# A change to a kernel

A Trainium2 kernel in raw Bass. Each change is traced through the code before it is run; then its result is given, and at the end why.

## The inputs

From the reference program:

~~~python
kernel_name = 'mk_xattn_seq_d2_seqx_r8_8b004c'
~~~

The reference program's inputs, by name, type and shape:

~~~text
x: float32 [4, 256, 160]
ctx_2048: float32 [4, 1601, 256]
fside_Bx4x4_0: float32 [4, 4, 4]
fside_S_0: float32 [256]
L0_xattn_w_q: float32 [160, 160]
L0_xattn_w_k: float32 [256, 160]
L0_xattn_w_v: float32 [256, 160]
L0_xattn_w_k_ip: float32 [256, 160]
L0_xattn_w_v_ip: float32 [256, 160]
L0_xattn_w_out: float32 [160, 160]
L0_xattn_b_out: float32 [160]
L1_xattn_W_q: float32 [160, 160]
L1_xattn_W_k: float32 [256, 160]
L1_xattn_W_v: float32 [256, 160]
L1_xattn_W_k_ip: float32 [256, 160]
L1_xattn_W_v_ip: float32 [256, 160]
L1_xattn_W_out: float32 [160, 160]
L1_xattn_b_out: float32 [160]
~~~

## The kernel

This version passes the check below. Parts that the changes do not touch are left out, as marked.

~~~python
from contextlib import ExitStack
import numpy as np
import concourse.bass as bass
from concourse import mybir
F32 = mybir.dt.float32
BF16 = mybir.dt.bfloat16
F16 = mybir.dt.float16
U32 = mybir.dt.uint32
ALU = mybir.AluOpType
ACT = mybir.ActivationFunctionType
AX = mybir.AxisListType
P = 128
B, S, D, C = 4, 256, 160, 256
H, DH = 20, 8
TOK = 1601
IP = (8, 4)
TXT = (TOK - IP[0], TOK - IP[1])
NT = (TOK + P - 1) // P
NPAD = NT * P
NK = 1600
PAIRS = H // 2
G = B * PAIRS
NH = S // P
U = B * NH
# ... lines 25 to 38 left out
def build(nc, x, ctx_in, bbox, spatial, w, consts, out):
    top = ExitStack()
    with top:
        def sbuf(name, shape, dt, stack=top):
            return stack.enter_context(nc.sbuf_tensor(name, shape, dt))
        KS = [nc.dram_tensor(f"k_parts_{l}", [H, B, 3, DH, NK], BF16).ap() for l in range(2)]
        QS = [nc.dram_tensor(f"q_parts_{l}", [H, 6, DH, B, S], BF16).ap() for l in range(2)]
        VS = [nc.dram_tensor("v_cols_0", [PAIRS, B, P, NT, 2 * VW[0]], F32).ap(),
              nc.dram_tensor("v_cols_1", [PAIRS, B, P, 2 * NT * 2 * VW[1]], F16).ap()]
        ps_x = top.enter_context(nc.psum_tensor("ps_x", [P, 2, 512], F32))
        ps_y = top.enter_context(nc.psum_tensor("ps_y", [P, 2, 512], F32))
        ps_t = top.enter_context(nc.psum_tensor("ps_t", [P, 2, 512], F32))
        ps_v = top.enter_context(nc.psum_tensor("ps_v", [P, 512], F32))
        ps_n = top.enter_context(nc.psum_tensor("ps_n", [P, 512], F32))
        banks = [ps_x[:, 0], ps_x[:, 1], ps_y[:, 0], ps_y[:, 1], ps_t[:, 0], ps_t[:, 1], ps_v[:, :], ps_n[:, :]]
        K = dict(
            ident=sbuf("ident", [P, P], F32), identb=sbuf("identb", [P, P], BF16), fold=sbuf("fold", [P, 2 * VW[0]], F32),
            xq=sbuf("xq", [P, U, D], F32),
            ipT=sbuf("ipT", [P, 2, B, IP[0]], F32),
            eh=sbuf("eh", [P, B, NT, XW], F16), el=sbuf("el", [P, B, NT, XW], F16),
            inv=sbuf("inv", [P, 3, B], F32),
            res=sbuf("res", [P, G * NH * 2 * VW[1]], F32),
            n2=sbuf("n2", [P, G, 4], F32),
            kb=sbuf("kb", [P, RING, NPAD], BF16),
            qb=sbuf("qb", [P, RING, 2 * S], BF16),
        )
        for layer in range(2):
            with ExitStack() as st:
                n = IP[layer]
                L = dict(
                    parts=(sbuf(f"qp0_{layer}", [P, 3, U * P], BF16, st), sbuf(f"qp1_{layer}", [D - P, 3, U * P], BF16, st)),
                    kq_loaded=[st.enter_context(nc.semaphore(f"kq_loaded_{m}_{layer}")) for m in range(RING)],
                    sent=[st.enter_context(nc.semaphore(f"sent_{m}_{layer}")) for m in range(2)],
                    wo=(sbuf(f"wo0_{layer}", [P, D], F32, st), sbuf(f"wo1_{layer}", [D - P, D], F32, st)),
                    bv=tuple(sbuf(f"bv{i}_{layer}", [b - a, B, D], F32, st) for i, (a, b) in enumerate(token_rows(layer))),
# ... lines 74 to 79 stand in the diff
                             v1_sent=st.enter_context(nc.semaphore("v1_sent")), v_sent=st.enter_context(nc.semaphore("v_sent")))
                    with ExitStack() as first:
                        e32 = sbuf("e32", [P, NT, C], F32, first)
                        ctx_loaded = first.enter_context(nc.semaphore("ctx_loaded"))
# ... lines 84 to 92 stand in the diff
CHUNK_AT = ({0: (1, 3), 2: (1, 4), 3: (1, 5), 5: (1, 6), 7: (1, 7), 8: (2, 0), 10: (2, 1), 11: (2, 2)},
            {0: (1, 1), 2: (1, 2), 3: (1, 3), 5: (1, 4), 6: (1, 5), 8: (1, 6), 9: (1, 7), 11: (2, 0)})
PRODUCTS_AT = {1: (0, 1), 2: (2, 3), 4: (4, 5), 7: (6, 7), 9: (8, 9), 10: (10, 11), 12: (12,)}
def send_cut_v(sp, VS, L, b):
    sp.dma_start(VS[1][:, bass.ds(b, 1)].rearrange("g b p n -> p b g n"), L["vcut"][:].rearrange("p g c t i n -> p g (c t i n)")).then_inc(L["v1_sent"], 16)
def load_pair(sp, K, L, layer, KS, QS, k, o, first=False):
    n = o % RING
    loaded = L["kq_loaded"][n]
    for i in range(2):
        for j, parts in K_RUNS:
            src = KS[bass.ds(2 * (k + o // B) + i, 1), o % B, 0:parts, :, 0:TXT[layer]].rearrange("h j d k -> (h j d) k")
            r0 = 48 * i + DH * j
            sp.dma_start(K["kb"][r0:r0 + DH * parts, n, 0:TXT[layer]], src).then_inc(loaded, 16)
    if first:
        sp.wait_ge(L["sent"][0], 16 * 6)
    for i in range(2):
        src = QS[bass.ds(2 * (k + o // B) + i, 1), :, :, o % B, :].rearrange("h j d q -> (h j d) q")
        sp.dma_start(K["qb"][48 * i:48 * i + 48, n, i * S:(i + 1) * S], src).then_inc(loaded, 16)
def result_of(K, layer):
    return K["res"][:, 0:G * NH * 2 * VW[layer]].rearrange("p (g h i v) -> p g h i v", g=G, h=NH, i=2)
def prepare(nc, K, L, banks, ctx_in, w, e32, ctx_loaded, KS, QS, VS):
    with ExitStack() as st:
        def sbuf(name, shape, dt):
            return st.enter_context(nc.sbuf_tensor(name, shape, dt))
        def sem(name):
            return st.enter_context(nc.semaphore(name))
# ... lines 119 to 127 left out
        wv = sbuf("wv", [P, 2, 2 * D + IP[1]], F32)
# ... lines 129 to 134 left out
        weights_in, init = sem("weights_in"), sem("init")
        pool_init = sem("pool_init")
        filled = [sem(f"filled_{n}") for n in range(8)]
        freed = [sem(f"freed_{n}") for n in range(8)]
        ip_done, k0_done, k1_done, k2_done = sem("ip_done"), sem("k0_done"), sem("k1_done"), sem("k2_done")
        k_sent = sem("k_sent")
        amax_done, amax_all, bits = sem("amax_done"), sem("amax_all"), sem("bits")
        vh_done = sem("vh_done")
        centred, exp_done, sm_step = sem("centred_0"), sem("exp_done_p"), sem("sm_step")
        smax = K["res"][:, RR * KC:RR * KC + U * H]
        ssum = K["n2"][:].rearrange("p g h -> p (g h)")[:, 0:U * H]
        eh_done, el_done = sem("eh_done"), sem("el_done")
# ... lines 147 to 149 left out
        with nc.Block() as block:
            @block.sync
            def _(sp):
                def load(b):
                    src = ctx_in[b] if isinstance(b, int) else ctx_in[bass.ds(b, 1)].rearrange("a t c -> (a t) c")
                    sp.dma_start(e32[:, 0:NT - 1, :], src[0:P * (NT - 1)].rearrange("(t p) c -> p t c", p=P)).then_inc(ctx_loaded, 16)
                    sp.dma_start(e32[0:LAST, NT - 1, :], src[P * (NT - 1):TOK]).then_inc(ctx_loaded, 16)
                def send(b):
                    if isinstance(b, int) and b == B - 1:
                        sp.wait_ge(k_sent, 16 * SENDS * (B - 1))
                        sp.wait_ge(pool_init, 6)
                        load_pair(sp, K, L, 0, KS[0], QS[0], 0, 0, first=True)
                    for m, r0, rows, l, h0 in KSEG:
                        sp.wait_ge(k2_done, KI * b + 4 * (m + 1))
                        sp.wait_ge(init, 1)
                        for part in range(3):
                            dst = KS[l][h0:h0 + rows // DH, bass.ds(b, 1), part]
# ... lines 167 to 169 left out
                    for j in range(2):
                        for part in range(3):
                            dst = KS[1][H - KREST // DH:H, bass.ds(b, 1), part].rearrange("h b d (g j k) -> h b d g j k", j=2, k=KC)[:, :, :, :, j]
# ... lines 173 to 185 left out
                def turn(b):
# ... lines 187 to 189 left out
                    load(b)
# ... lines 191 to 197 left out
            def _(pe):
                def batch(b, first):
                    def bank(n):
                        if n >= 8 or not first:
# ... lines 202 to 229 left out
                    for t in range(NT):
                        n = TR + KI + t
                        ps = bank(n)
                        for c in range(2):
                            last = pe.matmul(ps[:, 0:2 * D + IP[1]], ctxT[:, c, t * P:(t + 1) * P], wv[:, c, :],
# ... lines 235 to 239 left out
            def copy_transposed(eng, copy, b, n):
# ... lines 241 to 244 left out
                copy(dst, src).then_inc(freed[n], 1)
# ... lines 246 to 249 left out
            def v_pieces(n, t, rows):
                dots = banks[n % 8][0:rows, 2 * D:2 * D + IP[1]].unsqueeze(1).unsqueeze(1).to_broadcast([rows, PAIRS, 2, IP[1]])
# ... lines 252 to 255 left out
            def _(act):
                def batch(b, first):
                    for n in range(TR) if first else (1, 3, 4, 5):
                        copy_transposed(act, nc.scalar.copy, b, n)
                    if first:
                        act.wait_ge(centred, 1)
                        nc.scalar.activation(L["sc"][:], L["sc"][:], ACT.Exp).then_inc(exp_done, 1)
                    if not first:
                        act.wait_ge(k_sent, 16 * SENDS * b)
                    for n in range(KI):
                        m, kc = n // 4, n % 4
                        act.wait_ge(filled[(TR + n) % 8], fills(b, TR + n))
                        nc.scalar.copy(kp[:, m, 0, kc * KC:(kc + 1) * KC], banks[(TR + n) % 8][:, 0:KC]).then_inc(k0_done, 1)
# ... lines 269 to 276 left out
                    if not first:
                        act.wait_ge(v_sent, 16 * 2 * b)
                        act.wait_ge(L["v1_sent"], 16 * b)
                    for t in range(NT):
# ... lines 281 to 283 left out
                        nc.scalar.copy(vaug[0:rows, :, t, :, 0:DH], banks[n % 8][0:rows, 0:D].rearrange("p (g i d) -> p g i d", g=PAIRS, i=2))
# ... lines 285 to 292 left out
            def _(pool):
# ... lines 294 to 296 left out
                for l, ones in ((0, vaug[:, :, :, :, DH]), (1, vcut[:, :, 0, :, :, DH])):
                    rows = TXT[l] - P * (NT - 1)
                    nc.gpsimd.memset(ones[:, :, 0:NT - 1], 1.0)
                    last = nc.gpsimd.memset(ones[0:rows, :, NT - 1], 1.0)
# ... lines 301 to 325 left out
            def _(dve):
# ... lines 327 to 335 left out
                def link(ins):
# ... lines 337 to 339 left out
                centre(nc.vector, link, L, 0, L["mask"], smax).then_inc(centred, 1)
                def batch(b, first):
                    for n in () if first else (0, 2, 6):
                        copy_transposed(dve, nc.vector.tensor_copy, b, n)
                    if not first:
                        dve.wait_ge(filled[LASTF % 8], fills(b, LASTF) - 4)
                    tok = slice(IP[0] - IP[1], IP[0])
                    ip = K["ipT"][:, :, b, tok] if isinstance(b, int) else K["ipT"][:, :, bass.ds(b, 1), tok].rearrange("p c b n -> p c (b n)")
                    nc.vector.tensor_copy(wv[:, :, 2 * D:2 * D + IP[1]], ip).then_inc(ip_done, 1)
                    nc.vector.tensor_reduce(amax[:, 0:1], e32[:], AX.XY, ALU.max, apply_absolute_value=True).then_inc(amax_done, 1)
                    for n in range(KI):
# ... lines 351 to 354 left out
                        if not first or n >= RR:
# ... lines 356 to 360 left out
                        if n == 1:
                            dve.wait_ge(amax_all, b + 2)
                            if not first:
                                dve.wait_ge(el_done, 2 * b)
                                dve.wait_ge(freed[LASTF % 8], fills(b - 1, LASTF))
                            if first:
# ... lines 367 to 375 left out
                            nc.vector.tensor_scalar(field[:, 0], total[:], -1, 386, ALU.mult, ALU.add)
                            nc.vector.tensor_scalar(field[:, 1], total[:], -132, None, ALU.add).then_inc(bits, 1)
                            dve.wait_ge(bits, 6 * b + 5)
                            inv = K["inv"][:, :, b:b + 1] if isinstance(b, int) else K["inv"][:, :, bass.ds(b, 1)]
                            nc.vector.tensor_scalar(inv.bitcast(U32), field[:, 1].unsqueeze(2), 23, None, ALU.logical_shift_left)
                            nc.vector.tensor_scalar(scales[:], field[:, 0], 23, None, ALU.logical_shift_left).then_inc(bits, 1)
                            dve.wait_ge(bits, 6 * b + 6)
                        if n in (5, 6):
                            t0, t1, rows = ((0, NT - 1, P), (NT - 1, NT, TXT[1] - P * (NT - 1)))[n - 5]
                            dve.wait_ge(eh_done, 2 * b + n - 4)
                            nc.vector.scalar_tensor_tensor(out=context_part(K["el"], rows, b, t0, t1), in0=e32[0:rows, t0:t1, :],
                                                           scalar=scales[0:rows, 0:1].bitcast(F32),
                                                           in1=context_part(K["eh"], rows, b, t0, t1), op0=ALU.mult, op1=ALU.subtract).then_inc(el_done, 1)
                    if first:
                        dve.wait_ge(exp_done, 1)
                        link(normalise(nc.vector, link, L, 0, None, ssum))
                    for t in range(NT):
                        n = TR + KI + t
                        rows = min(P, TXT[1] - t * P)
                        dve.wait_ge(vh_done, NT * b + t + 1)
                        for which, dst, src in v_pieces(n, t, rows):
                            for i in range(2):
                                last = nc.vector.scalar_tensor_tensor(out=dst[1][:, :, i], in0=src[:, :, i],
                                                                      scalar=scales[0:rows, which:which + 1].bitcast(F32),
                                                                      in1=dst[0][:, :, i], op0=ALU.mult, op1=ALU.subtract)
                        last.then_inc(freed[n % 8], 1)
# ... lines 402 to 408 stand in the diff
        def sem(name):
            return st.enter_context(nc.semaphore(f"{name}_{layer}"))
        R1 = D - P
        n = IP[layer]
        W = H * n
        CH = ((0, P), (P, D))
        RC = token_rows(layer)
        tok = slice(IP[0] - n, IP[0])
        wq = w["wq"][layer]
        xT0, xT1 = sbuf("xT0", [P, U * P], F32), sbuf("xT1", [P, U * P], F32)
        qT = (sbuf("qT0", [P, U * P], F32), sbuf("qT1", [P, U * P], F32))
        w0, w1 = sbuf("wq0", [P, D], F32), sbuf("wq1", [P, D], F32)
        parts = L["parts"]
        r = (sbuf("qr0", [P, U * P], F32), sbuf("qr1", [R1, U * P], F32))
        wki, wvi = sbuf("wki", [P, 2, D], F32), sbuf("wvi", [P, 2, D], F32)
        bias = sbuf("bias", [P, D], F32)
        mask_k = (sbuf("mask_k0", [P, W], F32), sbuf("mask_k1", [R1, W], F32))
        mask_v = tuple(sbuf(f"mask_v{i}", [b - a, D], F32) for i, (a, b) in enumerate(RC))
        ip_rep = sbuf("ip_rep", [P, 2, B, W], F32)
        kip = (sbuf("kip0", [P, B, n], F32), sbuf("kip1", [R1, B, n], F32))
        bk = (sbuf("bk0", [P, B, H, n], F32), sbuf("bk1", [P, B, H, n], F32))
        w_in, loaded, padded = sem("w_in"), sem("loaded"), sem("padded")
        turned, xT_done, made, q_done = sem("turned"), sem("xT_done"), sem("made"), sem("q_done")
        cut = (sem("cut_0"), sem("cut_1"))
        rep_done, kip_made, kip_out, bk_done = sem("rep_done"), sem("kip_made"), sem("kip_out"), sem("bk_done")
        bv_made, bv_done, sc_made = sem("bv_made"), sem("bv_done"), sem("sc_made")
        if first:
            x, ctx_in, e32, ctx_loaded, bbox = first
            tokens = sbuf("tokens", [B * IP[0], C], F32)
            boxes = sbuf("boxes", [P, B, 4, 4], F32)
            grid = sbuf("grid", [P, 1 + NH], F32)
            cond = sbuf("cond", [P, 4, B, 4], F32)
            inside = sbuf("inside", [P, B, 4], F32)
# ... lines 442 to 448 stand in the diff
                def load(dst, src, signal=loaded):
                    sp.dma_start(dst, src).then_inc(signal, 16)
                if first:
                    load(K["ident"][:], consts["ident"], first_in)
                    for h in range(2):
                        load(K["xq"][:, h * NH * 2:(h + 1) * NH * 2], x[2 * h:2 * h + 2].rearrange("b (h p) c -> p (b h) c", p=P), first_in)
                    load(w0[:], wq[0:P], w_in)
                    load(w1[0:R1], wq[P:D], w_in)
                    for b in range(B):
                        load(tokens[b * IP[0]:(b + 1) * IP[0], :], ctx_in[b, TOK - IP[0]:TOK, :], first_in)
                if not first:
                    load(w0[:], wq[0:P], w_in)
                    load(w1[0:R1], wq[P:D], w_in)
                load(wki[:], w["wk_ip"][layer].rearrange("(c p) n -> p c n", p=P))
                load(wvi[:], w["wv_ip"][layer].rearrange("(c p) n -> p c n", p=P))
                if first:
                    load(e32[:, 0:NT - 1, :], ctx_in[0, 0:P * (NT - 1)].rearrange("(t p) c -> p t c", p=P), ctx_loaded)
                    sp.wait_ge(zeroed, 1)
                    load(e32[0:TOK - P * (NT - 1), NT - 1, :], ctx_in[0, P * (NT - 1):TOK, :], ctx_loaded)
                load(mask_k[0][:], consts[f"mask_k{layer}"][0:P])
                load(mask_k[1][:], consts[f"mask_k{layer}"][P:D])
                for i, (a, b) in enumerate(RC):
                    load(mask_v[i][:], consts[f"mask_v{layer}"][a:b])
                load(L["wo"][0][:], w["wo"][layer][0:P])
                load(L["wo"][1][:], w["wo"][layer][P:D])
                load(bias[:], w["bo"][layer].partition_broadcast(P))
                if first:
# ... lines 476 to 481 stand in the diff
                    for j, part in enumerate(Q_PART):
                        dst = QS[h0:h0 + nh, j].rearrange("h d b q -> h d (b q)")
                        load(dst, parts[m][:, part, :], L["sent"][m])
                    if layer and m == 0:
                        load_pair(sp, K, L, layer, KS, QS, 0, 0, first=True)
            @block.tensor
            def _(pe):
                if first:
                    pe.wait_ge(first_in, 16 * (3 + B))
                    for c in range(2):
                        last = pe.transpose(banks[7][:, c * B * IP[0]:(c + 1) * B * IP[0]], tokens[:, c * P:(c + 1) * P],
                                            K["ident"][0:B * IP[0], 0:B * IP[0]])
                    last.then_inc(ip_turned, 1)
                for u in range(U):
                    pe.transpose(banks[u // 4][:, (u % 4) * P:(u % 4 + 1) * P], K["xq"][:, u, 0:P], K["ident"][:])
                    last = pe.transpose(banks[2 + u // 4][0:R1, (u % 4) * P:(u % 4 + 1) * P], K["xq"][:, u, P:D], K["ident"][:])
                last.then_inc(turned, 1)
                pe.wait_ge(w_in, 32)
                pe.wait_ge(padded, 2 * (P // R1 - 1))
                pe.wait_ge(xT_done, 4)
                if first:
                    pe.wait_ge(ip_out, 1)
                for m, (c0, c1) in enumerate(CH):
                    for h in range(2):
                        ps = banks[4 + 2 * m + h][0:c1 - c0, :]
                        pe.matmul(ps, w0[:, c0:c1], xT0[:, h * 512:(h + 1) * 512], start=True, stop=False)
                        pe.matmul(ps, w1[:, c0:c1], xT1[:, h * 512:(h + 1) * 512], start=False, stop=True).then_inc(made, 1)
                pe.wait_ge(loaded, 16 * NLOAD)
                for i, (a, b) in enumerate(CH):
                    for c in range(2):
# ... lines 512 to 517 stand in the diff
                    for i, (r0, r1) in enumerate(RC):
                        for c in range(2):
                            last = pe.matmul(banks[2 + b][0:r1 - r0, i * D:(i + 1) * D], ip_rep[:, c, b, r0:r1], wvi[:, c, :],
                                             start=(c == 0), stop=(c == 1))
                    last.then_inc(bv_made, 1)
                pe.wait_ge(q_done, 4)
                pe.wait_ge(bk_done, 2)
                pe.wait_ge(bv_done, B)
                pe.wait_ge(padded, 4 * (P // R1 - 1))
                for u in range(U):
                    for i in range(2):
                        last = pe.matmul(banks[u][:, 0:W], qT[i][:, u * P:(u + 1) * P], bk[i][:, u // NH].rearrange("p h n -> p (h n)"),
                                         start=(i == 0), stop=(i == 1))
                    last.then_inc(sc_made, 1)
            @block.scalar
            def _(act):
                if first:
                    act.wait_ge(ip_turned, 1)
                    nc.scalar.copy(K["ipT"][:].rearrange("p c b n -> p (c b n)"), banks[7][:, 0:2 * B * IP[0]]).then_inc(ip_out, 1)
                act.wait_ge(turned, 1)
                for h in range(2):
                    nc.scalar.copy(xT0[:, h * 512:(h + 1) * 512], banks[h]).then_inc(xT_done, 1)
                for m in range(2):
                    for h in range(2):
                        act.wait_ge(made, 2 * m + h + 1)
                        nc.scalar.copy(qT[m][0:(P, R1)[m], h * 512:(h + 1) * 512], banks[4 + 2 * m + h][0:(P, R1)[m], :]).then_inc(q_done, 1)
# ... lines 544 to 549 stand in the diff
            @block.gpsimd
            def _(pool):
                for r0 in range(R1, P, R1):
                    nc.gpsimd.memset(xT1[r0:r0 + R1, :], 0.0).then_inc(padded, 1)
                    nc.gpsimd.memset(w1[r0:r0 + R1, :], 0.0).then_inc(padded, 1)
                for r0 in range(R1, P, R1):
                    nc.gpsimd.memset(qT[1][r0:r0 + R1, :], 0.0).then_inc(padded, 1)
                    nc.gpsimd.memset(bk[1][r0:r0 + R1].rearrange("p b h n -> p (b h n)"), 0.0).then_inc(padded, 1)
                pool.wait_ge(padded, 4 * (P // R1 - 1))
                pool.wait_ge(loaded, 16 * NLOAD)
                if first:
                    pool.wait_ge(first_in, 16 * (3 + B))
                nc.gpsimd.tensor_tensor(L["base"][:], K["xq"][:], bias[:].unsqueeze(1).to_broadcast([P, U, D]), ALU.add)
            def cut_parts(eng, m, q):
                steps = cut[m]
                eng.tensor_copy(parts[m][:, 0], q).then_inc(steps, 1)
                eng.wait_ge(steps, 1)
                eng.tensor_tensor(r[m][:], q, parts[m][:, 0], ALU.subtract).then_inc(steps, 1)
                eng.wait_ge(steps, 2)
                eng.tensor_copy(parts[m][:, 1], r[m][:]).then_inc(steps, 1)
                eng.wait_ge(steps, 3)
                eng.tensor_tensor(parts[m][:, 2], r[m][:], parts[m][:, 1], ALU.subtract).then_inc(steps, 1)
            @block.vector
            def _(dve):
                vec = nc.vector
                if first:
                    vec.memset(e32[64:P, NT - 1, :], 0.0).then_inc(zeroed, 1)
                dve.wait_ge(turned, 1)
                for h in range(2):
                    vec.tensor_copy(xT1[0:R1, h * 512:(h + 1) * 512], banks[2 + h][0:R1, :]).then_inc(xT_done, 1)
                if first:
                    dve.wait_ge(ip_out, 1)
                for c in range(2):
# ... lines 583 to 588 stand in the diff
                dve.wait_ge(kip_out, 2)
                for i in range(2):
                    rows = CH[i][1] - CH[i][0]
                    vec.tensor_tensor(bk[i][0:rows], kip[i][:].unsqueeze(2).to_broadcast([rows, B, H, n]),
                                      mask_k[i][:].rearrange("p (h n) -> p h n", n=n).unsqueeze(1).to_broadcast([rows, B, H, n]),
                                      ALU.mult).then_inc(bk_done, 1)
                for b in range(B):
                    dve.wait_ge(bv_made, b + 1)
                    for i, (r0, r1) in enumerate(RC):
                        last = vec.tensor_tensor(L["bv"][i][:, b, :], banks[2 + b][0:r1 - r0, i * D:(i + 1) * D], mask_v[i][:], ALU.mult)
                    last.then_inc(bv_done, 1)
                dve.wait_ge(q_done, 4)
                cut_parts(vec, 1, qT[1][0:R1])
                if first:
                    done = [0]
                    def link(ins):
                        done[0] += 1
                        ins.then_inc(dve_step, 1)
                        dve.wait_ge(dve_step, done[0])
                    dve.wait_ge(boxes_in, 48)
                    for h in range(NH):
                        for c, (coord, at, op) in enumerate(((0, 0, ALU.is_le), (1, 1 + h, ALU.is_le), (2, 0, ALU.is_ge), (3, 1 + h, ALU.is_ge))):
                            last = vec.tensor_scalar(cond[:, c], boxes[:, :, :, coord], grid[:, at:at + 1], None, op)
                        link(last)
                        link(vec.tensor_tensor(cond[:, 0:2], cond[:, 0:2], cond[:, 2:4], ALU.mult))
                        link(vec.tensor_tensor(inside[:], cond[:, 0], cond[:, 1], ALU.mult))
                        vec.tensor_scalar(L["mask"][:, h:U:NH, 0, 4:8], inside[:], -NEG, NEG, ALU.mult, ALU.add)
                        link(vec.tensor_reduce(covered[:], inside[:], AX.X, ALU.max))
                        link(vec.tensor_scalar(L["mask"][:, h:U:NH, 0, 0:4], covered[:].unsqueeze(2).to_broadcast([P, B, 4]), NEG, None, ALU.mult))
def attend(nc, K, L, layer, KS, QS, VSs, ps_x, ps_y, ps_t, ps_v, ps_n):
    with ExitStack() as st:
        def sbuf(name, shape, dt):
            return st.enter_context(nc.sbuf_tensor(f"{name}_{layer}", shape, dt))
        def sem(name):
            return st.enter_context(nc.semaphore(f"{name}_{layer}"))
# ... lines 624 to 641 left out
        ready = sem("ready")
        kq_loaded = L["kq_loaded"]
        v_loaded = [sem(f"v_loaded_{n}") for n in range(2)]
        chunk_made, chunk_max = sem("chunk_made"), sem("chunk_max")
        m1, m2, m3, m_parts = sem("m1"), sem("m2"), sem("m3"), sem("m_parts")
        m_turned, m_rows = sem("m_turned"), sem("m_rows")
        st_made, exp_done = sem("st_made"), sem("exp_done")
        if layer:
            half_done, low_done, norm_made, norm_out = sem("half_done"), sem("low_done"), sem("norm_made"), sem("norm_out")
            v_placed = sem("v_placed")
        else:
            acc_made, acc_out, turned, turned_out = sem("acc_made"), sem("acc_out"), sem("turned"), sem("turned_out")
# ... lines 654 to 677 left out
        with nc.Block() as block:
            @block.sync
            def _(sp):
                sp.wait_ge(ready, 2)
                def load(k, o):
                    s = 4 * k + o
                    sp.wait_ge(st_made, NT * (s - RING + 1))
                    sp.wait_ge(ready, 2)
                    load_pair(sp, K, L, layer, KS, QS, k, o)
# ... lines 687 to 693 left out
                for s in range(1, RING):
                    load_pair(sp, K, L, layer, KS, QS, 0, s)
# ... lines 696 to 700 left out
                with sp.Fori(1, G // 4, 1) as k:
                    for o in range(4):
                        load_v(k, o - 3)
                        load(k, o)
# ... lines 705 to 709 left out
            def _(pe):
# ... lines 711 to 742 left out
                def turn_result(k, o):
# ... lines 744 to 748 left out
                    for h in range(NH):
# ... lines 750 to 777 left out
                def unit(k, o, q):
# ... lines 779 to 786 left out
                    b, c0 = (o - 1) % B, (1, AT)[hh // NH]
# ... lines 788 to 812 left out
            def _(act):
                def step(k, o):
                    s = 4 * k + o
                    def unit_out(d, hh):
# ... lines 817 to 820 left out
                        i, h = hh // NH, hh % NH
# ... lines 822 to 830 left out
                        nc.scalar.copy(dst, ps[:, v0:v0 + cols]).then_inc(norm_out, 1)
                    unit_out(-2, 3)
                    if has(k, o, -2) and not layer:
                        act.wait_ge(acc_made, s - 1)
                        nc.scalar.copy(acc[:, o % 2, :], ps_v[:, 0:S]).then_inc(acc_out, 1)
                    for t in range(NT):
                        if t in (4, 7, 10):
                            unit_out(-1, t // 3 - 1)
                        if t == MAX_AT and has(k, o, 1):
                            act.wait_ge(m_turned, s + 2)
                            nc.scalar.copy(qb[KROWS:KROWS + 2, (o + 1) % RING, :], maxima_bank(o)).then_inc(m_rows, 1)
                        if has(k, o, 0):
# ... lines 843 to 851 left out
                            if layer and (t % 2 == 1 or t == NT - 1):
                                t0 = t - t % 2
                                act.wait_ge(exp_done, NT * s + t + 1)
                                nc.scalar.copy(ph[:, o % 2, t0:t + 1, :], pe32[:, 0, t0:t + 1, :]).then_inc(half_done, 1)
                        if t == 6 and not layer and has(k, o, -2):
# ... lines 857 to 859 left out
                            src = ps_n[:, 0:32 * NH].rearrange("p (h n) -> p h n", h=NH)[:, :, 0:2 * cols]
                            nc.scalar.copy(dst, src).then_inc(turned_out, 1)
# ... lines 862 to 920 left out
                            low(t // 2 - 1)
                    low(HALVES - 1)
                steps(dve, step)
def centre(vec, link, L, layer, extra, smax):
    n = IP[layer]
    sc = L["sc"]
    if layer:
        link(vec.tensor_tensor(sc[:], sc[:], extra[:].rearrange("p u h n -> p u (h n)"), ALU.add))
    else:
        for u in range(U):
            last = vec.tensor_tensor(sc[:, u].rearrange("p (h n) -> p h n", n=n), sc[:, u].rearrange("p (h n) -> p h n", n=n),
                                     extra[:, u].to_broadcast([P, H, n]), ALU.add)
        link(last)
    flat = sc[:].rearrange("p u (h n) -> p (u h) n", n=n)
    link(vec.tensor_reduce(smax[:], flat, AX.X, ALU.max))
    return vec.tensor_tensor(flat, flat, smax[:].unsqueeze(2).to_broadcast([P, U * H, n]), ALU.subtract)
def normalise(vec, link, L, layer, spat, ssum):
    n = IP[layer]
    flat = L["sc"][:].rearrange("p u (h n) -> p (u h) n", n=n)
    link(vec.tensor_reduce(ssum[:], flat, AX.X, ALU.add))
    link(vec.reciprocal(ssum[:], ssum[:]))
    if layer:
# ... lines 943 to 949 stand in the diff
        def sem(name):
            return st.enter_context(nc.semaphore(f"{name}_{layer}"))
# ... lines 952 to 958 stand in the diff
        text = sbuf("text", [P, U, D], F32)
        both = sbuf("both", [P, U, D], F32)
        oT = (sbuf("oT0", [P, U, P], F32), sbuf("oT1", [D - P, U, P], F32))
        dve_step = sem("dve_step")
        pT_made, pT_out0, o_made, o_out = sem("pT_made"), sem("pT_out0"), sem("o_made"), sem("o_out")
        pT_out1 = sem("pT_out1") if len(RC) > 1 else None
# ... lines 965 to 989 stand in the diff
                        sp.dma_start(out[b, h * P:(h + 1) * P, :], K["xq"][:, u, :]).then_inc(stored, 16)
                    sp.wait_ge(stored, 16 * U)
# ... lines 992 to 1003 stand in the diff
                        last = pe.transpose(banks[u][0:r1 - r0, i * P:(i + 1) * P], sc[:, u, r0:r1], K["ident"][:])
                    last.then_inc(pT_made, 1)
                for u in range(U):
                    pe.wait_ge(pT_out0, u + 1)
                    if len(RC) > 1:
                        pe.wait_ge(pT_out1, u + 1)
                    for i in range(len(RC)):
                        last = pe.matmul(banks[u][:, 0:D], pT[i][:, u, :], bv[i][:, u // NH, :], start=(i == 0), stop=(i == len(RC) - 1))
                    last.then_inc(o_made, 1)
                for u in range(U):
                    pe.wait_ge(o_out, u + 1)
                    for i, (a, b) in enumerate(CH):
                        last = pe.transpose(banks[u][0:b - a, i * P:(i + 1) * P], both[:, u, a:b], K["ident"][:])
                    last.then_inc(oT_made, 1)
                for u in range(U):
                    pe.wait_ge(oT_out0, u + 1)
                    pe.wait_ge(oT_out1, u + 1)
                    for i in range(2):
                        last = pe.matmul(banks[u][:, 0:D], oT[i][:, u, :], L["wo"][i][:], start=(i == 0), stop=(i == 1))
                    last.then_inc(y_made, 1)
            @block.scalar
# ... lines 1025 to 1032 stand in the diff
                    act.wait_ge(pT_made, u + 1)
                    nc.scalar.copy(pT[0][:, u, :], banks[u][0:RC[0][1], 0:P]).then_inc(pT_out0, 1)
                    if len(RC) > 1:
                        nc.scalar.copy(pT[1][:, u, :], banks[u][0:RC[1][1] - P, P:2 * P]).then_inc(pT_out1, 1)
                for u in range(U):
                    act.wait_ge(oT_made, u + 1)
                    nc.scalar.copy(oT[0][:, u, :], banks[u][:, 0:P]).then_inc(oT_out0, 1)
                    nc.scalar.copy(oT[1][:, u, :], banks[u][0:D - P, P:2 * P]).then_inc(oT_out1, 1)
            @block.vector
            def _(dve):
                done = [0]
                def link(ins):
                    done[0] += 1
                    ins.then_inc(dve_step, 1)
                    dve.wait_ge(dve_step, done[0])
                vec = nc.vector
# ... lines 1049 to 1056 stand in the diff
                    for b in range(B):
                        last = vec.tensor_scalar(ipn[:, b], ipn[:, b], K["inv"][:, 2, b:b + 1], SEM_SCALE, ALU.mult, ALU.mult)
                    link(last)
                    for b in range(B):
                        for h in range(NH):
                            g = slice(b, G, B)
                            last = vec.tensor_scalar(norm[:, g, h, :], root[:, g, h:4:NH], K["inv"][:, 0, b:b + 1], None, ALU.mult)
                    link(last)
                    link(vec.scalar_tensor_tensor(out=norm[:].rearrange("p g h i -> p (g h) i"), in0=sums, scalar=EPS,
                                                  in1=norm[:].rearrange("p g h i -> p (g h) i"), op0=ALU.mult, op1=ALU.max))
                    link(vec.reciprocal(norm[:], norm[:]))
                    for u in range(U):
                        b, h = u // NH, u % NH
                        g = slice(b, G, B)
                        dots = res[:, g, h, :, DH + 1:VW[1]]
                        last = vec.tensor_tensor(extra[:, u].rearrange("p (g i) n -> p g i n", i=2), dots,
                                                 norm[:, g, h, :].unsqueeze(3).to_broadcast([P, PAIRS, 2, n]), ALU.mult)
                    link(last)
                    for b in range(B):
                        e = extra[:, NH * b:NH * (b + 1)].rearrange("p u h n -> p (u h) n")
                        last = vec.tensor_tensor(e, e, ipn[:, b].unsqueeze(1).to_broadcast([P, NH * H, n]), ALU.mult)
# ... lines 1078 to 1084 stand in the diff
                        last = vec.tensor_scalar(rz[:, b:G:B], rz[:, b:G:B], K["inv"][:, 1, b:b + 1], None, ALU.mult)
                    link(last)
                for u in range(U):
                    b, h = u // NH, u % NH
                    g = slice(b, G, B)
                    last = vec.tensor_tensor(text[:, u].rearrange("p (g i d) -> p g i d", i=2, d=DH), res[:, g, h, :, 0:DH],
                                             rz[:, g, h, :].unsqueeze(3).to_broadcast([P, PAIRS, 2, DH]), ALU.mult)
                link(last)
                for u in range(U):
                    dve.wait_ge(o_made, u + 1)
                    vec.tensor_tensor(both[:, u, :], banks[u][:, 0:D], text[:, u, :], ALU.add).then_inc(o_out, 1)
                for u in range(U):
                    dve.wait_ge(y_made, u + 1)
                    vec.tensor_tensor(K["xq"][:, u, :], banks[u][:, 0:D], L["base"][:, u, :], ALU.add).then_inc(y_out, 1)
def kernel(**inputs):
    from concourse import bacc
    from concourse.bass_utils import run_bass_kernel_spmd
    nc = bacc.Bacc("TRN2", target_bir_lowering=False, num_devices=1)
    f = np.float32
    arrays, aps = {}, {}
    def give(name, a):
        a = np.ascontiguousarray(a)
        arrays[f"in_{name}"] = a
        aps[name] = nc.dram_tensor(f"in_{name}", a.shape, mybir.dt.from_np(a.dtype), kind="ExternalInput").ap()
# ... lines 1109 to 1120 left out
    give("c_ones", np.ones((P, P), f))
    give("c_fold", fold)
    give("c_grid", grid)
    for l in range(2):
        row, col = np.arange(D)[:, None] // DH, np.arange(H * IP[l])[None] // IP[l]
# ... lines 1126 to 1128 left out
    consts = {k[2:]: v for k, v in aps.items() if k.startswith("c_")}
# ... lines 1130 to 1136 left out
    build(nc, aps["x"], aps["ctx_2048"], aps["fside_Bx4x4_0"], aps["fside_S_0"], w, consts, out)
    r = run_bass_kernel_spmd(nc, [arrays], core_ids=[0])
    return r.results[0]["out_0"]
~~~

## The check

Each version is built for the chip and then run in the instruction-level simulator with its race detector on. The run must end, and the outputs must be finite and agree with the reference within bounds. A version can fail by a data race, a semaphore race, a deadlock, NaN or inf, wrong values, a read of memory that it has not written, or a refusal by the build. The simulator fills memory that was never written with NaN and refuses most reads of bytes that still belong to an earlier tile.

## Change 1, to the kernel above

~~~diff
--- before.py
+++ after.py
@@ -74,6 +74,9 @@
                     sc=sbuf(f"sc_{layer}", [P, U, H * n], F32, st),
                     base=sbuf(f"base_{layer}", [P, U, D], F32, st),
                 )
+                if layer:
+                    L.update(token_sq=sbuf("token_sq", [P, B, n], F32, st),
+                             spat=sbuf("spat", [P, NH], F32, st))
                 if not layer:
                     L.update(mask=sbuf("mask", [P, U, 1, n], F32, st), vaug=sbuf("vaug", [P, PAIRS, NT, 2, VW[0]], F32, st),
                              vcut=sbuf("vcut", [P, PAIRS, 2, NT, 2, VW[1]], F16, st),
@@ -84,9 +87,9 @@
                         queries(nc, K, L, 0, banks, w, consts, KS[0], QS[0], (x, ctx_in, e32, ctx_loaded, bbox))
                         prepare(nc, K, L, banks, ctx_in, w, e32, ctx_loaded, KS, QS, VS)
                 else:
-                    queries(nc, K, L, 1, banks, w, consts, KS[1], QS[1], None)
+                    queries(nc, K, L, 1, banks, w, consts, KS[1], QS[1], None, spatial)
                 attend(nc, K, L, layer, KS[layer], QS[layer], VS, ps_x, ps_y, ps_t, ps_v, ps_n)
-                close(nc, K, L, layer, banks, consts, spatial, out if layer else None)
+                close(nc, K, L, layer, banks, out if layer else None)
 def token_rows(layer):
     W = H * IP[layer]
     return ((0, min(P, W)),) + (((P, W),) if W > P else ())
@@ -402,7 +405,7 @@
                 batch(0, True)
                 with dve.Fori(1, B, 1) as b:
                     batch(b, False)
-def queries(nc, K, L, layer, banks, w, consts, KS, QS, first):
+def queries(nc, K, L, layer, banks, w, consts, KS, QS, first, spatial=None):
     with ExitStack() as st:
         def sbuf(name, shape, dt):
             return st.enter_context(nc.sbuf_tensor(f"{name}_{layer}", shape, dt))
@@ -442,7 +445,10 @@
             covered = sbuf("covered", [P, B], F32)
             boxes_in, dve_step, zeroed = sem("boxes_in"), sem("mask_step"), sem("zeroed")
             first_in, ip_turned, ip_out = sem("first_in"), sem("ip_turned"), sem("ip_out")
-        NLOAD = 7 + len(RC)
+        NLOAD = 7 + len(RC) + (NH + 1 if layer else 0)
+        if layer:
+            sq, ones = sbuf("sq", [P, 2, B, n], F32), sbuf("ones", [P, P], F32)
+            sq_done, sq_made = sem("sq_done"), sem("sq_made")
         with nc.Block() as block:
             @block.sync
             def _(sp):
@@ -476,6 +482,10 @@
                     load(boxes[:].rearrange("p b m c -> p (b m c)"), bbox.rearrange("b m c -> (b m c)").partition_broadcast(P), boxes_in)
                     load(grid[:], consts["grid"], boxes_in)
                     load(K["fold"][:], consts["fold"], boxes_in)
+                if layer:
+                    for h in range(NH):
+                        load(L["spat"][:, h:h + 1], spatial[h * P:(h + 1) * P].rearrange("(p o) -> p o", o=1))
+                    load(ones[:], consts["ones"])
                 for m in range(2):
                     sp.wait_ge(cut[m], 4)
                     h0, nh = ((0, P // DH), (P // DH, R1 // DH))[m]
@@ -512,6 +522,11 @@
                         last = pe.matmul(banks[i][0:b - a, 0:B * n], wki[:, c, a:b], K["ipT"][:, c, :, tok],
                                          start=(c == 0), stop=(c == 1))
                 last.then_inc(kip_made, 1)
+                if layer:
+                    pe.wait_ge(sq_done, 1)
+                    for c in range(2):
+                        last = pe.matmul(banks[0][:, P:P + B * n], ones[:], sq[:, c], start=(c == 0), stop=(c == 1))
+                    last.then_inc(sq_made, 1)
                 pe.wait_ge(rep_done, 1)
                 pe.wait_ge(q_done, 2)
                 for b in range(B):
@@ -544,6 +559,9 @@
                 act.wait_ge(kip_made, 1)
                 for i, (a, b) in enumerate(CH):
                     nc.scalar.copy(kip[i][:].rearrange("p b n -> p (b n)"), banks[i][0:b - a, 0:B * n]).then_inc(kip_out, 1)
+                if layer:
+                    act.wait_ge(sq_made, 1)
+                    nc.scalar.copy(L["token_sq"][:].rearrange("p b n -> p (b n)"), banks[0][:, P:P + B * n])
                 for u in range(U):
                     act.wait_ge(sc_made, u + 1)
                     nc.scalar.activation(L["sc"][:, u], banks[u][:, 0:W], ACT.Copy, scale=SCALE)
@@ -583,6 +601,8 @@
                     last = vec.tensor_copy(ip_rep[:, c].rearrange("p b (h n) -> p b h n", n=n),
                                            K["ipT"][:, c, :, tok].unsqueeze(2).to_broadcast([P, B, H, n]))
                 last.then_inc(rep_done, 1)
+                if layer:
+                    vec.tensor_tensor(sq[:], K["ipT"][:, :, :, tok], K["ipT"][:, :, :, tok], ALU.mult).then_inc(sq_done, 1)
                 dve.wait_ge(q_done, 2)
                 cut_parts(vec, 0, qT[0][:])
                 dve.wait_ge(loaded, 16 * NLOAD)
@@ -943,7 +963,7 @@
         s4 = ssum[:].rearrange("p (b h k) -> p b h k", b=B, h=NH)
         link(vec.tensor_tensor(s4, s4, spat[:].unsqueeze(1).unsqueeze(3).to_broadcast([P, B, NH, H]), ALU.mult))
     return vec.tensor_tensor(flat, flat, ssum[:].unsqueeze(2).to_broadcast([P, U * H, n]), ALU.mult)
-def close(nc, K, L, layer, banks, consts, spatial, out):
+def close(nc, K, L, layer, banks, out):
     with ExitStack() as st:
         def sbuf(name, shape, dt):
             return st.enter_context(nc.sbuf_tensor(f"{name}_{layer}", shape, dt))
@@ -952,7 +972,6 @@
         n = IP[layer]
         CH = ((0, P), (P, D))
         RC = token_rows(layer)
-        tok = slice(IP[0] - n, IP[0])
         sc, bv = L["sc"], L["bv"]
         pT = tuple(sbuf(f"pT{i}", [b - a, U, P], F32) for i, (a, b) in enumerate(RC))
         rz = sbuf("rz", [P, G, NH, 2], F32)
@@ -965,25 +984,17 @@
         oT_made, oT_out0, oT_out1 = sem("oT_made"), sem("oT_out0"), sem("oT_out1")
         y_made, y_out = sem("y_made"), sem("y_out")
         if layer:
-            NLOAD = NH + 1
-            shapes_in, stored = sem("shapes_in"), sem("stored")
-            root_done, sq_done, sq_made = sem("root_done"), sem("sq_done"), sem("sq_made")
+            stored, root_done = sem("stored"), sem("root_done")
             centred, exp_done, prob_done = sem("centred"), sem("exp_done"), sem("prob_done")
             extra = sbuf("extra", [P, U, H, n], F32)
             smax, ssum = sbuf("smax", [P, U * H], F32), sbuf("ssum", [P, U * H], F32)
             norm = sbuf("norm", [P, G, NH, 2], F32)
             root = sbuf("root", [P, G, 4], F32)
-            sq = sbuf("sq", [P, 2, B, n], F32)
-            ones = sbuf("ones", [P, P], F32)
             ipn = sbuf("ipn", [P, B, n], F32)
-            spat = sbuf("spat", [P, NH], F32)
         with nc.Block() as block:
             if layer:
                 @block.sync
                 def _(sp):
-                    for h in range(NH):
-                        sp.dma_start(spat[:, h:h + 1], spatial[h * P:(h + 1) * P].rearrange("(p o) -> p o", o=1)).then_inc(shapes_in, 16)
-                    sp.dma_start(ones[:], consts["ones"]).then_inc(shapes_in, 16)
                     for u in range(U):
                         sp.wait_ge(y_out, u + 1)
                         b, h = u // NH, u % NH
@@ -992,12 +1003,6 @@
             @block.tensor
             def _(pe):
                 if layer:
-                    pe.wait_ge(shapes_in, 16 * NLOAD)
-                    pe.wait_ge(sq_done, 1)
-                    for c in range(2):
-                        last = pe.matmul(banks[6][:, 0:B * n], ones[:], sq[:, c], start=(c == 0), stop=(c == 1))
-                    last.then_inc(sq_made, 1)
-                    pe.wait_ge(root_done, 2)
                     pe.wait_ge(prob_done, 1)
                 for u in range(U):
                     for i, (r0, r1) in enumerate(RC):
@@ -1025,8 +1030,7 @@
             def _(act):
                 if layer:
                     nc.scalar.activation(root[:], K["n2"][:], ACT.Sqrt).then_inc(root_done, 1)
-                    act.wait_ge(sq_made, 1)
-                    nc.scalar.activation(ipn[:].rearrange("p b n -> p (b n)"), banks[6][:, 0:B * n], ACT.Sqrt).then_inc(root_done, 1)
+                    nc.scalar.activation(ipn[:], L["token_sq"][:], ACT.Sqrt).then_inc(root_done, 1)
                     act.wait_ge(centred, 1)
                     nc.scalar.activation(sc[:], sc[:], ACT.Exp).then_inc(exp_done, 1)
                 for u in range(U):
@@ -1049,8 +1053,6 @@
                 res = result_of(K, layer)
                 sums = res.rearrange("p g h i v -> p (g h) i v")[:, :, :, DH]
                 if layer:
-                    vec.tensor_tensor(sq[:], K["ipT"][:, :, :, tok], K["ipT"][:, :, :, tok], ALU.mult).then_inc(sq_done, 1)
-                    dve.wait_ge(shapes_in, 16 * NLOAD)
                     dve.wait_ge(root_done, 2)
                     link(vec.tensor_scalar(ipn[:], ipn[:], EPS, None, ALU.max))
                     link(vec.reciprocal(ipn[:], ipn[:]))
@@ -1078,7 +1080,7 @@
                     link(last)
                     centre(vec, link, L, 1, extra, smax).then_inc(centred, 1)
                     dve.wait_ge(exp_done, 1)
-                    normalise(vec, link, L, 1, spat, ssum).then_inc(prob_done, 1)
+                    normalise(vec, link, L, 1, L["spat"], ssum).then_inc(prob_done, 1)
                 link(vec.reciprocal(rz[:].rearrange("p g h i -> p (g h) i"), sums))
                 if layer:
                     for b in range(B):
~~~

### Trace

1. Hunks in order.
- Layer 1 `L` gains `token_sq` [P,4,4] F32 (64 B) and `spat` [P,2] (8 B).
- `queries` receives `spatial`; `close` loses `consts, spatial`.
- `NLOAD` in `queries` grows by NH+1 for layer 1. New `sq` [P,2,4,4] (128 B), `ones` [P,P] (512 B), semaphores `sq_done`, `sq_made`.
- SP adds two `spat` loads and one `ones` load on `loaded`.
- PE adds two matmuls into `banks[0][:, 128:144]`, between the kip and bv groups.
- ACT adds a copy from those columns into `token_sq`, after the kip copies and before the score copies, with no increment.
- DVE adds the square, after `rep_done`.
- `close` loses `tok`, the loads, `sq`, the `banks[6]` matmul and the PE wait `root_done >= 2`. Its ACT takes the root of `L["token_sq"]`, and `normalise` gets `L["spat"]`.

2. Load count. Unconditional loads on `loaded` are wki, wvi, two mask_k, two wo and bias, which is 7, plus len(RC) mask_v. For layer 1, W = 20*4 = 80, so RC = ((0,80),), giving 8. The new loads are h=0, h=1 and ones, which is 3 = NH+1. The total is 11 and the waits ask for 176. All eleven DMAs are issued before SP reaches `sp.wait_ge(cut[m], 4)`, so nothing circular holds them. `cut_parts(vec, 0, ...)` precedes the DVE wait on `loaded`. Only the full total is waited for, so partial DMA increments cannot satisfy it early. Count and progress both hold.

3. Operands of the new matmul. `ones[:]` [128,128] F32 is stationary and `sq[:, c]` [128,4,4] is moving, 16 columns; the output is [128,16]. `ones` is covered by `pe.wait_ge(loaded, 16 * NLOAD)` earlier on PE; `sq` by `sq_done >= 1`. The DVE square reads `K["ipT"]`, written in layer 0 and complete by then. Both inputs are the same SBUF tensor and start at partition 0. These are legal.

4. Does `start=True` at c=0 harm the kip result in bank 0? By the Trainium skill's page on PSUM, it clears the written bits of the bank, not the data. The kip group for i=0 has closed (c=1, `stop=True`) and bank 1 is separate. Columns 0:16 keep their values, and 128:144 receive c=0 then accumulate c=1. The sums are right if nothing interferes.

5. Who else touches bank 0 at that time? PE order in layer 1:
- kip i=0 into `banks[0][0:128, 0:16]`, kip i=1 into `banks[1][0:32, 0:16]`, then `last.then_inc(kip_made, 1)`.
- `pe.wait_ge(sq_done, 1)`, then `pe.matmul(banks[0][:, P:P + B * n], ...)` twice.

ACT order:
- `act.wait_ge(kip_made, 1)`, then `nc.scalar.copy(kip[0]..., banks[0][0:128, 0:16]).then_inc(kip_out, 1)`, then the bank 1 copy.

The question is whether PE's write into bank 0 is ordered after ACT's read of bank 0. The only wait between `kip_made` and the new matmul is on `sq_done`. That increment comes from DVE's square, issued after `rep_done` and before `dve.wait_ge(q_done, 2)`; it depends on nothing ACT does after `kip_made`. `kip_out` is awaited by DVE (`dve.wait_ge(kip_out, 2)`), and PE sees it only through `bk_done`, waited much later. Hence no edge orders the two.

6. Do they overlap in time? PE reaches kip only after 176 on `loaded`, with `xT_done` and `made` behind it. The DVE square needs only the two xT1 copies and the ip_rep copies first, so `sq_done` is very likely already 1. The moment kip i=1 completes, ACT starts reading bank 0 across partitions 0..127 while PE starts its write to the same bank, all four quadrants. The columns differ (0:16 against 128:144), but the Trainium skill's PSUM page states that a different address in the same bank and quadrant still collides, and that the guard must be by bank and quadrant. This is a bank conflict on the natural schedule.

7. A second place: the new ACT copy reads `banks[0][:, 128:144]` after `sq_made`. The next PE writer of bank 0 is the score matmul u=0, into `banks[0][:, 0:80]`. Its waits are `q_done >= 4`, `bk_done >= 2`, `bv_done >= 4` and `padded`. `q_done` comes from ACT copies before the kip copies; `bk_done` follows `kip_out = 2`, incremented before the new copy; `bv_done` is DVE's work on banks 2..5. The new copy increments nothing. No wait orders it before score u=0. The bv matmuls and cutting give it plenty of time, so an actual overlap is unlikely, yet the order is missing here also.

8. The original bank 0 use for comparison: kip copy → `kip_out` → `bk_done` → PE score. That chain covered every reader before the diff; the two new accesses lie outside it at both ends.

9. DVE on bank 0: none of its instructions reads banks 0 or 1 here. The bv products use banks 2..5 and are unaffected by the insertion.

10. `close`. Removing `pe.wait_ge(root_done, 2)`: PE still waits `prob_done`, which follows DVE's `root_done >= 2` wait and everything after it. `banks[6]` is no longer used before its transpose. The DVE read of `ipn` follows the second `root_done` increment. `L["token_sq"]` is written on ACT in the queries block and read on ACT after the whole attend block; `sc` is carried across blocks likewise, through waits such as `centred`. What a block's end orders is not printed, but two whole blocks separate write from read. Shapes [P,4,4] match. `L["spat"][:]` is [P,2], written under the `loaded` total. No name is left dangling in the printed lines: `NLOAD`, `tok`, `shapes_in` and `consts` have no further printed use in `close`.

11. Space: 72 B more across layer 1 and 640 B more inside `queries`; the total cannot be formed and the growth is small.

12. Weighing. Loads, operands, values and the close block hold. The first fault is in layer 1 `queries`: PE writes bank 0 at columns 128:144 while ACT reads bank 0 at columns 0:16, ordered by nothing and nearly simultaneous. The second, ACT's unsignalled copy against score u=0, is of the same class and comes later. The byte ranges are disjoint, so only bank granularity exposes it; the check counts a bank conflict as a data race. The forecast is a race failure at bank 0.

Verdict before the run: it fails with a data race (chance of passing: 10 in 100).

### Result

The version failed with a data race.

~~~text
PsumBankConflict: PSUM bank conflict (core 0): Activation READ(ps_x) and the earlier PE WRITE(ps_x) both use PSUM bank 0, partitions 0-31, and nothing orders them: the earlier instruction is PE instruction #2900 and engine Activation is only synchronized with PE instructions through #2898.
Prior Instruction I-3844 :  PE Matmult out=[dt.float32@ps_x_set+128:[[1024, 128], [1, 16]]] in=[dt.float32@sq_1_set+16:[[32, 128], [1, 16]], dt.float32@ones_1_set:[[128, 128], [1, 128]]] start_tensor_calc=False stop_tensor_calc=True tile_size=(128, 128) tile_position=(0, 0)  update:S[sq_made_1]++1
Current Instruction I-3889 : ACT TensorCopy wait:S[kip_made_1]>=1 out=[dt.float32@kip0_1_set:[[16, 128], [1, 16]]] in=[dt.float32@ps_x_set:[[1024, 128], [1, 16]]]  update:S[kip_out_1]++1
~~~

## Trying a fix

Step 5 found it: PE's I-3844, `sq_made_1`, writes bank 0 unordered against ACT's I-3889, the kip copy; ACT knows PE only through #2898, not #2900. Step 7's unsignalled copy repeats the slip. PE needs `kip_out` before the matmul and a new signal before the scores.

~~~diff
--- before.py
+++ after.py
@@ -449,5 +449,5 @@
         if layer:
             sq, ones = sbuf("sq", [P, 2, B, n], F32), sbuf("ones", [P, P], F32)
-            sq_done, sq_made = sem("sq_done"), sem("sq_made")
+            sq_done, sq_made, sq_out = sem("sq_done"), sem("sq_made"), sem("sq_out")
         with nc.Block() as block:
             @block.sync
@@ -525,4 +525,5 @@
                 if layer:
                     pe.wait_ge(sq_done, 1)
+                    pe.wait_ge(kip_out, 2)
                     for c in range(2):
                         last = pe.matmul(banks[0][:, P:P + B * n], ones[:], sq[:, c], start=(c == 0), stop=(c == 1))
@@ -539,4 +540,6 @@
                 pe.wait_ge(bk_done, 2)
                 pe.wait_ge(bv_done, B)
+                if layer:
+                    pe.wait_ge(sq_out, 1)
                 pe.wait_ge(padded, 4 * (P // R1 - 1))
                 for u in range(U):
@@ -562,5 +565,5 @@
                 if layer:
                     act.wait_ge(sq_made, 1)
-                    nc.scalar.copy(L["token_sq"][:].rearrange("p b n -> p (b n)"), banks[0][:, P:P + B * n])
+                    nc.scalar.copy(L["token_sq"][:].rearrange("p b n -> p (b n)"), banks[0][:, P:P + B * n]).then_inc(sq_out, 1)
                 for u in range(U):
                     act.wait_ge(sc_made, u + 1)
~~~

Both ends of the new use of bank 0 are now ordered: kip copies before the square sums, their copy before score u=0. Neither wait is circular: the kip copies need only `kip_made`, already issued, and the last copy needs only `sq_made`. One semaphore is added and no tile. The remaining risk is a fault in `close` hidden behind this one, such as `token_sq` or `spat` across blocks, which rests on unprinted block-end ordering; a pass is likely. Chance of passing: 90 in 100.

The patched version passed the check.

The pass confirms the two links together: `kip_out` before the square sums and `sq_out` before the scores. They cure the fault, though the patched version was not run on a chip. Count 1 would cover bank 0; count 2 gives up the overlap of PE's new matmuls with ACT's bank 1 copy. No run tested the `sq_out` hunk alone, but the code needs it. No part of the change is lost. The risk named before the run was overstated, because printed waits cover both tiles. DVE, which reads `spat`, has itself waited for `16 * NLOAD` on `loaded`. The copy into `token_sq` now reaches PE through `sq_out` and comes back to ACT through `sc_made`, before ACT takes the root.

## Why change 1 failed

The deciding rule is the PSUM page's in the Trainium skill: ordering is owed per bank and quadrant, so disjoint columns do not excuse it. Before the change PE wrote nothing to bank 0 between kip and scores, and `kip_out` reached the scores through DVE. A chip could be harmed too: that page records `PSUM_COLLISION` and wrong reads when such accesses overlap (not run on a chip).

The trace in hindsight. Step 5 decided it by showing that `sq_done` orders nothing after ACT's read; step 6 applied the bank and quadrant rule. The message confirms that pair.

Step 10 is false where it says `sc` is carried "through waits such as `centred`". DVE increments `centred` after reading `sc` in `centre`; the printed wait before that read is `dve.wait_ge(root_done, 2)`, fed by ACT. Its conclusion on `token_sq` holds in the patched version, through `sq_out` and `sc_made`, but the trace rested it partly on the unprinted ordering at a block's end. Its "two whole blocks" is a miscount too: in the printed code only attend's block lies whole between the write and the read. Step 5 is too narrow where PE sees `kip_out` "only through `bk_done`": `bv_done` follows DVE's `kip_out` wait too. Both are waited for after the new matmul, so nothing changes.

Recounted and right: 8 + 3 = 11 loads, 176; 80 score columns; 72 and 640 bytes.

Step 7's second fault, the unsignalled copy against score u=0, follows from the code, but the failing run stopped before showing it. The patched version orders that pair through `sq_out`.

To carry over. When a matmul is put into spare columns of a PSUM bank already in use, check both ends by bank and quadrant: waits, direct or through a chain, must order its write against every other engine's reads and writes there, and must order its own reader against the next access there by another engine.
